# A change to a kernel

A Trainium2 kernel in raw Bass for eight cores. Each change is traced through the code before it is run; then its result is given, and at the end why.

## The inputs

From the reference program:

~~~python
kernel_name = 'mk_macaron_d2_jaxref_r4_1ac6cd'
~~~

The reference program's inputs, by name, type and shape, before any split over the cores:

~~~text
L0_attn_x: float32 [2, 2048, 256]
L0_attn_norm1_w: float32 [256]
L0_attn_norm2_w: float32 [256]
L0_attn_in_proj_w: float32 [1280, 256]
L0_attn_out_proj_w: float32 [256, 256]
L0_attn_fc_w: float32 [1024, 256]
L0_attn_proj_w: float32 [256, 1024]
L0_ffn_gamma: float32 [256]
L0_ffn_beta: float32 [256]
L0_ffn_w_q: float32 [2048, 256]
L0_ffn_keys: float32 [8, 64, 2, 128]
L0_ffn_key_in: float32 [4096, 256]
L0_ffn_key_out: float32 [4096, 256]
L1_attn_wq: float32 [16, 256, 16]
L1_attn_bq: float32 [16, 1, 16]
L1_attn_wk: float32 [16, 256, 16]
L1_attn_bk: float32 [16, 1, 16]
L1_attn_wv: float32 [16, 256, 16]
L1_attn_bv: float32 [16, 1, 16]
L1_attn_wo: float32 [256, 256]
L1_attn_bo: float32 [256]
L1_ffn_gate_W: float32 [256, 8]
L1_ffn_gate_b: float32 [8]
L1_ffn_expert_W: float32 [8, 256, 256]
L1_ffn_expert_b: float32 [8, 256]
~~~

## The kernel

This version passes the check below. Parts that the changes do not touch are left out, as marked.

~~~python
from contextlib import ExitStack
import numpy as np
import concourse.bass as bass
from concourse import mybir
F32 = mybir.dt.float32
F16 = mybir.dt.float16
BF16 = mybir.dt.bfloat16
U32 = mybir.dt.uint32
U16 = mybir.dt.uint16
ALU = mybir.AluOpType
ACT = mybir.ActivationFunctionType
AX_X = mybir.AxisListType.X
P = 128
D = 256
DH = D // P
LN_EPS = 1e-5
def wait_count(eng, sem, count):
    if count > 0:
        eng.wait_ge(sem, count)
# ... lines 20 to 34 left out
    def sb(self, name, shape, dt=F32):
        return self.stack.enter_context(self.nc.sbuf_tensor(f"{self.name}_{name}", shape, dt))
    def ps(self, name, shape, dt=F32):
        return self.stack.enter_context(self.nc.psum_tensor(f"{self.name}_{name}", shape, dt))
    def sem(self, name):
        self.sems.append(self.nc.alloc_semaphore(name=f"{self.name}_{name}"))
        return self.sems[-1]
# ... lines 42 to 53 left out
def row_statistics(c, st, NT, mean, rstd, var_eps=None, x=None, x_in=None):
# ... lines 55 to 61 left out
    def statistics(dve):
# ... lines 63 to 76 left out
        dve.scalar_tensor_tensor(out=w[1][:], in0=w[3][:], scalar=0.25, in1=w[2][:],
                                 op0=ALU.mult, op1=ALU.add).then_inc(var_ready, 1)
# ... lines 79 to 97 left out
def peer_ffn(nc, name, x, st, ident, ident16, NALL, NT, w, yT_dram, keys_dram, x_in=None):
    gamma, beta, w_q, keysT, key_inT, key_out = w
    H, K, NK, KD = 8, 8, 64, 128
    NE = NK * NK
    NJ = NE // P
    JG = 4
    NG = NJ // JG
    HK = H * K
    S = 2 * H * NK
    HM = P // 4
    NB = 4
    MQ = P // 2 // NB
    WS = 4096.0
    KS = 64.0
    PS = 16.0
    RING = 4
    LAG = 3
    LEAD = 4
    with Chip(nc, name) as c:
# ... lines 117 to 134 left out
        with Chip(nc, name + "a") as a:
# ... lines 136 to 139 left out
            RY = 4
# ... lines 141 to 185 left out
            with nc.Block() as block:
# ... lines 187 to 222 left out
                def _(dve):
                    statistics(dve)
                    def y_pair(i, k):
                        wait_count(dve, transposed, i - RY + 1)
                        for a in range(2):
                            t = 2 * i + a
                            ins = dve.tensor_scalar(y[:, i % RY, a, :], tile_of(x, t), mean[:, one(t)], rstd[:, one(t)],
                                                    ALU.subtract, ALU.mult)
                        ins.then_inc(y_ready, 1)
                    def stats_pair(i, k):
                        dve.wait_ge(yT_ready, i + 1)
                        for h in range(DH):
                            st = bst[:, h, i, :]
                            ins = dve.bn_stats(st, yT[:, i % RY, h, :, :].rearrange("p a n -> p (a n)"))
                        ins.then_inc(stats_done, 1)
# ... lines 238 to 250 left out
                    dve.tensor_scalar(rv[:], mv[:, :, 1], 1e-5, None, ALU.add).then_inc(var_ready, 1)
# ... lines 252 to 263 left out
                    dve.tensor_copy(xbias_wide[:], xbias[:].unsqueeze(2).broadcast_to([P, DH, P])).then_inc(affine_ready, 1)
# ... lines 265 to 307 left out
                def _(act):
# ... lines 309 to 324 left out
                    for n, pairs in enumerate(FOLDS):
                        pairs_of(act, FOLDS[n - 1] if n else 2, pairs, yT_pair)
                        act.wait_ge(folded, n + 1)
                        act.activation(wc[:, n // 2, (n % 2) * 512:(n % 2 + 1) * 512], psW[:, n % 2, :],
                                       ACT.Copy).then_inc(fold_copied, 1)
# ... lines 330 to 333 left out
                    for h in range(DH):
                        act.activation(wcp[:, 0, h, :], wc[:, h, :], ACT.Identity, scale=xscale[:, h:h + 1]
                                       ).then_inc(scaled_high, 1)
                    for n in range(2):
                        act.wait_ge(shift_done, n + 1)
                        act.activation(shift_high[:, n * 512:(n + 1) * 512], psW[:, n, :], ACT.Copy, scale=KS)
                        act.activation(shift_wide[:, n * 512:(n + 1) * 512], psW[:, n, :], ACT.Copy, scale=KS
                                       ).then_inc(shift_copied, 1)
        with Chip(nc, name + "b") as b:
            sim = b.sb("sim", [P, S])
            top = b.sb("top", [P, 2 * H, K])
            topi = b.sb("topi", [P, 2 * H, K], U32)
            topf = b.sb("topf", [P, K, 2 * H], F16)
            pairs = b.sb("pairs", [P, H * K * K])
            pair = pairs[:].rearrange("p (h a b) -> p h a b", h=H, a=K)
            hot = pairs[:].bitcast(F16).rearrange("p (k n) -> p k n", k=K)
            best = b.sb("best", [P, K, H])
            pick = b.sb("pick", [P, K, H], U16)
            rank = b.sb("rank", [P, 2, HK], U16)
            ixy = b.sb("ixy", [P, 2, HK], F16)
            upper = b.sb("upper", [P, HK], F16)
            expo = b.sb("expo", [P, K, H])
            ex = b.sb("ex", [P, K, H])
            total = b.sb("total", [P, H])
            inv = b.sb("inv", [P, H])
            wt = b.sb("wt", [P, HK])
# ... lines 360 to 366 stand in the diff
            left = b.sb("left", [P, 2, HM, P], F16)
            right = b.sb("right", [P, 2, 2, HM, NJ], F16)
            A = b.sb("A", [P, 2, NJ, P])
            G = b.sb("G", [P, RING, JG * P])
            GP = b.sb("GP", [P, RING, 2, JG * P], F16)
            neg_ident = b.sb("neg_ident", [P, P], F16)
            BANKS = 3
            psO = b.ps("psO", [P, BANKS, 512])
# ... lines 375 to 377 left out
            psI = psS[:].bitcast(F16)
            sims_done, sim_copied, sim_used = (
                b.sem(n) for n in ("sims_done", "sim_copied", "sim_used"))
            expo_ready, ex_ready, cat_ready, cat_turned, catT_ready = (
                b.sem(n) for n in ("expo_ready", "ex_ready", "cat_ready", "cat_turned", "catT_ready"))
            factors_ready, built, A_ready = b.sem("factors_ready"), b.sem("built"), b.sem("A_ready")
# ... lines 384 to 389 stand in the diff
            out_high, out_low = b.sem("out_high"), b.sem("out_low")
            SPLITS = {(-LEAD, NG - 1): 4, (1 - LEAD, 0): 2, (1 - LEAD, 1): 2, (1 - LEAD, 2): 2,
                      (2 - LEAD, 0): 3, (2 - LEAD, 1): 3}
            assert sum(SPLITS.values()) == PIECES and JG * P == PIECE
            def splits(t, g):
                first = sum(n for at, n in SPLITS.items() if at < (t, g))
                return range(first, first + SPLITS.get((t, g), 0) if SPLIT_KEYS else first)
            def run(eng, step):
                for t in range(-LEAD, NT):
                    step(t, t // 2)
            def has(t):
# ... lines 401 to 406 stand in the diff
                @block.gpsimd
                def _(pool):
                    pool.iota(iota8[:], [[1, K], [0, 2 * HK]], base=0, channel_multiplier=0)
                    pool.iota(iota128[:], [[1, P]], base=0, channel_multiplier=0,
                              allow_small_or_imprecise_dtypes=True).then_inc(consts, 1)
                    def step(t, i, k=None):
                        for g in range(NG):
                            for i in splits(t, g):
                                pool.wait_ge(out_high, i + 1)
                                pool.tensor_tensor(piece_of(keyout, 1, i), G[:, i % RING, :], piece_of(keyout, 0, i),
                                                   ALU.subtract).then_inc(out_low, 1)
                    run(pool, step)
                @block.sync
                def _(sp):
                    def load_out_keys(i):
                        wait_count(sp, out_low, i - RING + 1)
                        src = key_out.rearrange("(c j) d -> c (j d)", j=NJ)
                        sp.dma_start(G[:, i % RING, :], src[:, i * PIECE:(i + 1) * PIECE]).then_inc(out_in[i % RING], 16)
                    def step(t, i, k=None):
                        k = t % 2 if k is None else k
                        u = t + LEAD
                        if has(u) and u >= LEAD:
                            wait_count(sp, o_done, NG * (u - RT + 1))
# ... lines 430 to 441 left out
                @block.tensor
                def _(pe):
                    PASSES = ((0, 0), (0, 1), (1, 0))
                    def experts(t, g, k, i):
                        if g == 0:
# ... lines 447 to 460 stand in the diff
                            pe.wait_ge(neg_ready, 1)
                        pe.wait_ge(high_ready, NG * t + g + 1)
# ... lines 463 to 469 stand in the diff
                            wait_count(pe, x_added, t - 1)
                        for j in range(JG):
                            jj = g * JG + j
                            for n, (gp, kp) in enumerate(PASSES):
                                mm = pe.matmul(psX[:, k, 0:D], GP[:, g % RING, gp, j * P:(j + 1) * P],
                                               keyout[:, kp, jj * D:(jj + 1) * D],
                                               start=(jj == 0 and n == 0), stop=(jj == NJ - 1 and n == 2))
                        mm.then_inc(prod_used, 1)
                    def build(u, q):
                        h = q // (NB // 2)
                        pe.wait_ge(factors_ready, 2 * u + h + 1)
                        wait_count(pe, A_ready, NB * u + q)
                        for n in range(MQ):
                            m = (q * MQ + n) % HM
                            for part in range(2):
                                for s in range(2):
                                    rows = slice(64 * s, 64 * s + 64)
                                    mm = pe.matmul(psA[:, s, n * NJ:(n + 1) * NJ], left[rows, h, m, :],
                                                   right[rows, h, part, m, :], start=(part == 0), stop=(part == 1))
# ... lines 489 to 499 left out
                    def turn(u):
                        pe.wait_ge(cat_ready, u + 1)
                        wait_count(pe, catT_ready, u)
                        wait_count(pe, sim_copied, 2 * min(u - 2 + LEAD, NT))
                        for n in range(NC):
                            mm = pe.transpose(psI[:, n * P:(n + 1) * P], cat[:, n, :, :].rearrange("p s n -> p (s n)"),
                                              ident16[:])
                        mm.then_inc(cat_turned, 1)
                    def step(t, i, k=None):
                        k = t % 2 if k is None else k
                        for g in range(NG):
# ... lines 511 to 513 left out
                                turn(t + 2)
                            if g % 2 == 1 and has(t + 1):
                                build(t + 1, g // 2)
                            if g >= LAG and has(t):
                                combine(t, g - LAG, k)
                            if g < LAG and has(t - 1):
# ... lines 520 to 526 stand in the diff
                    for g in range(NG - LAG, NG):
                        combine(NT - 1, g, 1)
                @block.scalar
                def _(act):
                    def split_high(t, g):
                        for i in splits(t, g):
                            act.wait_ge(out_in[i % RING], 16 * (i // RING + 1))
                            act.activation(piece_of(keyout, 0, i), G[:, i % RING, :], ACT.Copy, scale=KS)
                            act.activation(G[:, i % RING, :], G[:, i % RING, :], ACT.Copy, scale=KS).then_inc(out_high, 1)
                    def high(t, g):
                        act.wait_ge(prod_ready, NG * t + g + 1)
# ... lines 538 to 551 stand in the diff
                            if has(t):
                                act.wait_ge(o_done, NG * t + g + 1)
                                wait_count(act, prod_ready, NG * t + g - RING + 1)
                                act.activation(G[:, g % RING, :], bank(t, g), ACT.Gelu, scale=1 / KS
                                               ).then_inc(gelu_done, 1)
                            if has(before(t, g, 1)[0]):
                                high(*before(t, g, 1))
                            if g == 2 and has(t + 2):
                                v = t + 2
                                act.wait_ge(cat_turned, v + 1)
# ... lines 562 to 570 stand in the diff
                                turned = topf[:].rearrange("p k r -> p r k")
                                act.activation(turned[:, 0:H, :], topi[:, 0:H, :], ACT.Copy, scale=2.0)
                                act.activation(turned[:, H:2 * H, :], topi[:, H:2 * H, :], ACT.Copy).then_inc(topf_ready, 1)
                            if g % 2 == 1 and has(t + 1):
                                q = g // 2
                                act.wait_ge(built, NB * (t + 1) + q + 1)
                                wait_count(act, prod_ready, NG * t)
                                dst = A[:, 1 - k, :, :].rearrange("p j (s m) -> p s j m", s=2)[:, :, :, q * MQ:(q + 1) * MQ]
                                src = psA[:].rearrange("p s (m j) -> p s j m", j=NJ)
                                act.activation(dst, src, ACT.Copy, scale=PS / WS).then_inc(A_ready, 1)
# ... lines 581 to 588 stand in the diff
                    run(act, step)
                    high(NT - 1, NG - 1)
                    low(NT - 1, NG - 2)
                    low(NT - 1, NG - 1)
                @block.vector
                def _(dve):
                    flat = lambda ap: ap.rearrange("p h k -> p (h k)")
                    def product(t, g, k):
                        dve.wait_ge(gelu_done, NG * t + g + 1)
                        if g == 0:
                            dve.wait_ge(A_ready, NB * t + NB)
                        dve.tensor_tensor(bank(t, g), G[:, g % RING, :],
# ... lines 601 to 626 stand in the diff
                                if r % H == 0:
                                    dve.wait_ge(sim_copied, 2 * u + r // H + 1)
                                dve.max(top[:, r, :], sim[:, r * NK:(r + 1) * NK])
                        elif g == 1:
                            dve.drain()
                            for r in range(2 * H):
                                ins = dve.max_index(topi[:, r, :], top[:, r, :], sim[:, r * NK:(r + 1) * NK])
                            ins.then_inc(sim_used, 1)
                            dve.tensor_tensor(pair, top[:, 0:H, :].unsqueeze(3).broadcast_to([P, H, K, K]),
                                              top[:, H:2 * H, :].unsqueeze(2).broadcast_to([P, H, K, K]), ALU.add)
                        elif g == 2:
                            dve.drain()
                            for r in range(H):
                                dve.max(best[:, :, r], pair[:, r, :, :].rearrange("p a b -> p (a b)"))
                        elif g == 3:
                            dve.drain()
                            dve.tensor_tensor(expo[:], best[:], best[:, 0:1, :].broadcast_to([P, K, H]),
                                              ALU.subtract).then_inc(expo_ready, 1)
                            for r in range(H):
                                dve.max_index(pick[:, :, r], best[:, :, r], pair[:, r, :, :].rearrange("p a b -> p (a b)"))
                        elif g == 4:
                            dve.drain()
                            dve.tensor_scalar(rank[:, 0, :], flat(pick[:]), 3, None, ALU.logical_shift_right)
                            dve.tensor_scalar(rank[:, 1, :], flat(pick[:]), K - 1, None, ALU.bitwise_and)
                            dve.drain()
                            dve.tensor_tensor(hot, rank[:].rearrange("p a n -> p (a n)").unsqueeze(1).broadcast_to([P, K, 2 * HK]),
                                              iota8[:], ALU.is_equal)
                        elif g == 5:
                            dve.wait_ge(topf_ready, u + 1)
                            hv = hot.rearrange("p k (a r h) -> p (k a) r h", a=2, h=H)
                            of = topf[:].rearrange("p k (a h) -> p (k a) h", a=2).unsqueeze(2).broadcast_to([P, 2 * K, K, H])
                            dve.tensor_tensor(hv, hv, of, ALU.mult)
                        elif g == 6:
                            for width in (K // 2, K // 4):
                                dve.drain()
                                dve.tensor_tensor(hot[:, 0:width], hot[:, 0:width], hot[:, width:2 * width], ALU.add)
                            dve.drain()
                            dve.tensor_tensor(ixy[:].rearrange("p a n -> p (a n)"), hot[:, 0], hot[:, 1], ALU.add)
                            dve.drain()
                            dve.tensor_scalar(upper[:], ixy[:, 1, :], float(NJ), None, ALU.is_ge)
                        else:
                            twice = lambda ap: ap.unsqueeze(1).broadcast_to([P, 2, HK])
                            dve.wait_ge(ex_ready, u + 1)
                            dve.tensor_reduce(total[:], ex[:].rearrange("p k h -> p h k"), AX_X, ALU.add)
                            dve.drain()
                            wait_count(dve, cat_turned, u)
                            dve.reciprocal(inv[:], total[:])
                            dve.scalar_tensor_tensor(out=cat[:, 0, :, :], in0=twice(ixy[:, 1, :]), scalar=float(NJ),
                                                     in1=twice(ixy[:, 0, :]), op0=ALU.is_ge, op1=ALU.add)
# ... lines 676 to 690 stand in the diff
                        dve.scalar_tensor_tensor(out=xt, in0=psX[:, k, 0:D], scalar=0.5 / (PS * KS), in1=xt,
                                                 op0=ALU.mult, op1=ALU.add).then_inc(x_added, 1)
                    def row_stats(t):
                        dve.bn_stats(st[:, t, :], x[:, t, :])
                    def step(t, i, k=None):
                        k = t % 2 if k is None else k
# ... lines 697 to 708 stand in the diff
                                factors(t + 2, 0, g - 4, k)
                            if g == LAG + 2 and (has(t - 1) or has(t + 3)):
                                dve.drain()
                                if has(t - 1):
                                    row_stats(t - 1)
                            if has(t + 3):
# ... lines 715 to 718 left out
                    add_x(NT - 1, 1)
                    dve.drain()
                    row_stats(NT - 1)
def moe_ffn(nc, name, x, st, ident, NT, w, tokens=None, x_stored=None):
    gate_w, gate_b, expert_w, expert_b = w
    E, KTOP = 8, 2
    SCORE_EPS, W_MIN = 1e-4, 0.1
    KS = 512.0
    PASSES = ((0, 0), (0, 1), (1, 0))
    GT = 4
    NGR = NT // GT
    DUOS = 2 * E // 2
    with Chip(nc, name) as c:
        mean, rstd = c.sb("mean", [P, NT]), c.sb("rstd", [P, NT])
# ... lines 733 to 745 left out
        ex = c.sb("ex", [P, GT, E])
        total = c.sb("total", [P, GT])
# ... lines 748 to 751 left out
        two = c.sb("two", [P, GT, 2])
# ... lines 753 to 761 left out
        w_high, w_split, parts_ready = c.sem("w_high"), c.sem("w_split"), c.sem("parts_ready")
        gate_done, gate_copied = c.sem("gate_done"), c.sem("gate_copied")
        group_done = c.sem("group_done")
        logits_done, diff_ready, ex_ready, comb_ready = (
            c.sem(n) for n in ("logits_done", "diff_ready", "ex_ready", "comb_ready"))
# ... lines 767 to 772 left out
        def has(n):
            return 0 <= n < NGR
# ... lines 775 to 788 left out
        with nc.Block() as block:
            @block.gpsimd
            def _(pool):
                pool.iota(iota[:], [[1, E]], base=0, channel_multiplier=0).then_inc(consts, 1)
                def step(n, k):
                    for half in range(2 if has(n + 1) else 0):
                        pool.wait_ge(turn_copied, turns_before(n + 1) + half + 1)
                        tiles = slice(2 * half, 2 * half + 2)
                        pool.tensor_tensor(yTp[:, 1 - k, 1, tiles, :, :], yT[:, 1 - k, tiles, :, :],
                                           yTp[:, 1 - k, 0, tiles, :, :], ALU.subtract).then_inc(parts_ready, 1)
# ... lines 799 to 811 left out
            def _(pe):
# ... lines 813 to 849 left out
                def duo(n, u, k):
# ... lines 851 to 853 left out
                    if ep == 0:
                        pe.wait_ge(parts_ready, 2 * n + tp + 1)
# ... lines 856 to 879 left out
            def _(act):
# ... lines 881 to 892 left out
                def step(n, k):
# ... lines 894 to 896 left out
                    if n == -1:
                        act.wait_ge(w_in, 16 * (3 + DH))
                        for h in range(DH):
                            act.activation(ewp[:, 0, h, :], ew[:, h, :], ACT.Copy, scale=KS).then_inc(w_high, 1)
                    if has(n):
                        copy_comb(n)
                    if has(n + 1):
# ... lines 904 to 907 left out
                        act.activation(ex[:], diff[:], ACT.Exp).then_inc(ex_ready, 1)
                run(act, step)
            @block.vector
            def _(dve):
                statistics(dve)
                def normalise(n):
                    wait_count(dve, turned, turns_before(n - 1) + 2 if n > 0 else 0)
                    for a in range(GT):
                        t = GT * n + a
                        ins = dve.tensor_scalar(y[:, a, :], tile_of(x, t), mean[:, one(t)], rstd[:, one(t)],
                                                ALU.subtract, ALU.mult)
                    ins.then_inc(y_ready, 1)
# ... lines 920 to 927 left out
                def route_weights(n, k, piece):
                    wide = lambda ap: ap.unsqueeze(2).broadcast_to([P, GT, E])
                    if piece == 0:
                        dve.wait_ge(ex_ready, n + 1)
# ... lines 932 to 958 left out
                def combine(n, u, k):
                    ep, tp = u % (E // 2), u // (E // 2)
                    for q in range(2):
# ... lines 962 to 965 left out
                        for a in range(2):
                            ta = 2 * tp + a
                            xt = tile_of(x, GT * n + ta)
                            ins = dve.scalar_tensor_tensor(out=xt, in0=psY[:, u % 2, a, q * D:(q + 1) * D],
                                                           scalar=comb[:, k, ta, e:e + 1], in1=xt,
                                                           op0=ALU.mult, op1=ALU.add)
                    ins.then_inc(duo_used, 1)
                def add_bias(n, half):
# ... lines 974 to 977 left out
                    dve.tensor_tensor(xt, psB[:], xt, ALU.add).then_inc(bias_added, 1)
                dve.wait_ge(consts, 1)
                def step(n, k):
                    if n == -1:
                        normalise(0)
                        for h in range(DH):
                            dve.wait_ge(w_high, h + 1)
                            dve.scalar_tensor_tensor(out=ewp[:, 1, h, :], in0=ew[:, h, :], scalar=KS, in1=ewp[:, 0, h, :],
                                                     op0=ALU.mult, op1=ALU.subtract).then_inc(w_split, 1)
                        dve.tensor_scalar(eb[:], eb[:], KS, None, ALU.mult).then_inc(w_split, 1)
# ... lines 988 to 1013 left out
def recurrent_block(nc, name, x, st, ident, NT, SEQ, w):
    norm1, norm2, in_projT, out_projT, fcT, projT = w
    HD = 16
# ... lines 1017 to 1023 left out
    KS = 512.0
# ... lines 1025 to 1027 left out
    with Chip(nc, name) as c:
# ... lines 1029 to 1057 left out
        ms, root2, r2, r2t = (c.sb(n, [P, GT]) for n in ("ms", "root2", "r2", "r2t"))
# ... lines 1059 to 1062 left out
        PR = 3
# ... lines 1064 to 1083 left out
        def before(n, uses):
            return sum(uses(e) for e in range(-2, n))
# ... lines 1086 to 1109 left out
        with nc.Block() as block:
# ... lines 1111 to 1234 left out
            def _(act):
# ... lines 1236 to 1239 left out
                def copy_turned(dst, parts, base, half):
                    cols = slice(2 * half * P, 2 * (half + 1) * P)
                    src = psT[:].rearrange("p (h n) -> p h n", h=DH)
                    act.wait_ge(turned, base + half + 1)
                    act.activation(dst[:, :, cols], src, ACT.Copy)
                    act.activation(parts[:, 0, :, cols], src, ACT.Copy).then_inc(turn_copied, 1)
                def mean_square(n):
# ... lines 1247 to 1252 left out
                    act.activation(root2[:], ms[:], ACT.Sqrt, bias=r_eps[:], scale=1.0 / D).then_inc(root2_ready, 1)
                def hid_parts_high(n, m):
                    act.wait_ge(emptied, fc_base(n) + m + 1)
                    act.activation(hidp[:, 0, m, :], hid[:, m, :], ACT.Copy).then_inc(hid_high, 1)
# ... lines 1257 to 1261 left out
                def in_weights_high(hh):
                    act.wait_ge(w_scaled, hh + 1)
                    act.activation(wip[:, 0, hh, :], wi[:, hh, :], ACT.Copy, scale=KS).then_inc(w_high, 1)
                def step(n, k):
# ... lines 1266 to 1269 left out
                    if runs(n + 1):
                        wait_count(act, mixed_ready, n)
                        for m in range(TILES_P):
                            act.wait_ge(filled, proj_base(n) + m + 1)
                            dst = FIVE[1 - k][:, m // DH, m % DH, :]
                            src = psR[:, (proj_base(n) + m) % PR, :]
                            part = "qkvag"[m // DH]
                            if part in "qv":
                                ins = act.activation(dst, src, ACT.Copy, scale=1 / KS)
                            elif part == "k":
                                ins = act.activation(dst, src, ACT.Tanh, scale=1 / KS)
                            elif part == "a":
                                ins = act.activation(dst, src, ACT.Sigmoid, bias=two_bias[:], scale=1 / KS)
                            else:
                                ins = act.activation(dst, src, ACT.Sigmoid, scale=1 / KS)
                            ins.then_inc(emptied, 1)
# ... lines 1286 to 1296 left out
                    if runs(n - 1):
# ... lines 1298 to 1302 left out
                        for m in range(MF):
                            act.wait_ge(filled, fc_base(n) + m + 1)
                            act.activation(hid[:, m, :], psR[:, (fc_base(n) + m) % PR, :], ACT.Silu, scale=1 / KS).then_inc(emptied, 1)
# ... lines 1306 to 1308 left out
                    if n == -1:
                        act.wait_ge(w_scaled, DH + 1)
                        for w, parts in REST:
                            act.activation(parts[:, 0, :, :], w, ACT.Copy, scale=KS).then_inc(w_high, 1)
                run(act, step)
            @block.vector
            def _(dve):
# ... lines 1316 to 1321 left out
                dve.tensor_scalar(t1[:], t3[:], 1e-6, None, ALU.add).then_inc(sq1_ready, 1)
# ... lines 1323 to 1333 left out
                def in_weights_low(hh):
                    dve.wait_ge(w_high, hh + 1)
                    dve.scalar_tensor_tensor(out=wip[:, 1, hh, :], in0=wi[:, hh, :], scalar=KS, in1=wip[:, 0, hh, :],
                                             op0=ALU.mult, op1=ALU.subtract).then_inc(weights_ready, 1)
# ... lines 1338 to 1345 left out
                def normalise(n):
                    wait_count(dve, turned, turns_h1(n - 3) + 2 if n > 0 else 0)
                    for b in range(GT):
                        t = GT * n + b
                        ins = dve.tensor_scalar(y[:, b, :], tile_of(x, t), mean[:, one(t)], scale1[:, one(t)],
                                                ALU.subtract, ALU.mult)
                    ins.then_inc(y_ready, 1)
                def second_norm(n):
# ... lines 1354 to 1358 left out
                    for b in range(GT):
                        ins = dve.tensor_scalar(h2[:, b, :], x1[:, b, :], r2[:, b:b + 1], None, ALU.mult)
                    ins.then_inc(h2_ready, 1)
# ... lines 1362 to 1367 left out
                def recurrence(n, parity):
# ... lines 1369 to 1410 left out
                    dve.tensor_tensor(mixed[:], acc[:], v, ALU.add).then_inc(mixed_ready, 1)
                def finish(n):
# ... lines 1413 to 1415 left out
                    dve.scalar_tensor_tensor(out=xs, in0=psM[:].rearrange("p a n -> p (a n)"), scalar=RES / KS, in1=xs,
                                             op0=ALU.mult, op1=ALU.add).then_inc(mlp_added, 1)
                def first_residual(n):
# ... lines 1419 to 1425 left out
                    dve.scalar_tensor_tensor(out=x1f, in0=psX[:].rearrange("p a n -> p (a n)"), scalar=RES, in1=x1f,
                                             op0=ALU.mult, op1=ALU.add).then_inc(x1_ready, 1)
# ... lines 1428 to 1431 left out
                def split_rest(e):
                    w, parts = REST[e]
                    dve.wait_ge(w_high, DH + e + 1)
                    dve.scalar_tensor_tensor(out=parts[:, 1, :, :], in0=w, scalar=KS, in1=parts[:, 0, :, :],
                                             op0=ALU.mult, op1=ALU.subtract).then_inc(weights_ready, 1)
# ... lines 1437 to 1471 left out
def attention(nc, name, x, st, ident, identb, NB, NOWN, w, q_dram, k_dram, max_dram):
    wqk, bqk, wv, bv, woT, bo = w
    NH, HD = 16, 16
    NT = NB + NOWN
# ... lines 1476 to 1483 left out
    SCALE = float(1.0 / np.sqrt(HD))
    KB = 4
    ST = NOWN
    VC = 32
    GT = 4
    NG = NT // GT
# ... lines 1490 to 1492 left out
    with Chip(nc, name) as c:
        vaug = c.sb("vaug", [P, NH, NB, HD + 1])
        att = c.sb("att", [P, NH, ST, HD])
        with Chip(nc, name + "a") as a:
# ... lines 1497 to 1519 left out
            with nc.Block() as block:
# ... lines 1521 to 1524 left out
                def _(sp):
# ... lines 1526 to 1534 left out
                    for k in range(2):
                        sp.wait_ge(stored[k], 16 * 3 * DH * len(range(k, NG, 2)))
                @block.vector
                def _(dve):
                    statistics(dve)
                    def normalise(g):
                        wait_count(dve, turned, 2 * (g - 1))
                        for q in range(GT):
                            t = g * GT + q
                            ins = dve.tensor_scalar(y[:, g % 2, q, :], x[:, t, :], mean[:, one(t)], rstd[:, one(t)],
                                                    ALU.subtract, ALU.mult)
                        ins.then_inc(y_ready, 1)
                    def values(g):
                        wide = lambda ap: ap.rearrange("p (n e) -> p n e", n=NH)
                        dve.wait_ge(v_done, g + 1)
                        for t in range(GT):
                            ins = dve.tensor_tensor(vaug[:, :, GT * g + t, 0:HD],
                                                    wide(psV[:, t // 2, (t % 2) * D:(t % 2 + 1) * D]),
                                                    wide(bv_sb[:]), ALU.add)
                        ins.then_inc(v_copied, 1)
# ... lines 1555 to 1628 left out
        with Chip(nc, name + "b") as u_:
# ... lines 1630 to 1640 left out
            inv = u_.sb("inv", [P, ST])
# ... lines 1642 to 1663 left out
            with nc.Block() as block:
# ... lines 1665 to 1753 left out
                def _(act):
                    for n in steps:
                        for t in range(ST):
                            if runs(n):
                                wait_count(act, pv_done, ST * n + t - RP + 1)
                                for kb in range(KB):
                                    at = NB * n + KB * t + kb
                                    act.wait_ge(keys_done, at + 1)
                                    act.activation(pt[:, (ST * n + t) % RP, kb, :], psE[:, at % 3, :], ACT.Exp,
                                                   scale=SCALE).then_inc(exp_ready, 1)
                            if t == 1 and runs(n - 1):
                                act.wait_ge(pv_done, ST * n)
                                wait_count(act, o_turned, n - 1)
                                act.activation(oS[:], psO[:], ACT.Copy).then_inc(o_copied, 1)
                @block.vector
                def _(dve):
                    dve.wait_ge(consts, 1)
                    part_of = lambda j: mcat[:, j * ST:(j + 1) * ST]
                    def maxima(v):
# ... lines 1773 to 1783 left out
                        dve.tensor_tensor(part_of(2), mr[:], part_of(1), ALU.subtract).then_inc(m_ready, 1)
                    for n in steps:
                        for t in range(ST):
# ... lines 1787 to 1800 left out
                            if t == T_OUT and runs(n - 1):
# ... lines 1802 to 1804 left out
                                dve.tensor_reduce(osum[:], ov[:, :, 0:HD + 1, :], AX_X, ALU.add).then_inc(slot_read, 1)
# ... lines 1806 to 1810 left out
        with Chip(nc, name + "c") as o:
# ... lines 1812 to 1818 left out
            with nc.Block() as block:
# ... lines 1820 to 1824 left out
                def _(dve):
# ... lines 1826 to 1832 left out
                    for t in range(ST):
                        dve.wait_ge(projected, t + 1)
                        xt = x[:, NB + t, :]
                        dve.tensor_tensor(xt, psY[:, t % 2, 0:D], xt, ALU.add).then_inc(added, 1)
# ... lines 1837 to 1904 left out
def build(nc, a, out, q_dram, k_dram, max_dram, yT_dram, keys_dram):
    tokens = out.rearrange("(t p) d -> p t d", p=P)
    x_in = a["x"].rearrange("(t p) d -> p t d", p=P)
    NALL, NB, NOWN = x_in.shape[1], SEQ // P, tokens.shape[1]
# ... lines 1909 to 1925 left out
def kernel(L0_attn_x, L0_attn_norm1_w, L0_attn_norm2_w, L0_attn_in_proj_w, L0_attn_out_proj_w, L0_attn_fc_w,
# ... lines 1927 to 1931 left out
    weights = {
# ... lines 1933 to 1943 left out
    weights = {n: np.ascontiguousarray(v) for n, v in weights.items()}
# ... lines 1945 to 1966 left out
~~~

## The check

Each version is built for the chip and then run in the instruction-level simulator with its race detector on. The run must end, and the outputs must be finite and agree with the reference within bounds. A version can fail by a data race, a semaphore race, a deadlock, NaN or inf, wrong values, a read of memory that it has not written, or a refusal by the build. The simulator fills memory that was never written with NaN and refuses most reads of bytes that still belong to an earlier tile.

## Change 1, to the kernel above

~~~diff
--- before.py
+++ after.py
@@ -360,7 +360,7 @@
             NC = 4
             RUN = 4
             cat = b.sb("cat", [P, NC, 2, HK], F16)
-            catT = b.sb("catT", [P, 2, NC, P // 2, RUN], F16)
+            catT = b.sb("catT", [P, 2, 2, NC, HM, RUN], F16)
             iota8 = b.sb("iota8", [P, K, 2 * HK], U16)
             iota128 = b.sb("iota128", [P, P], F16)
             spot = b.sb("spot", [P, HM, NJ], F16)
@@ -384,6 +384,7 @@
             o_done, gelu_done, prod_ready, prod_used, x_added = (
                 b.sem(n) for n in ("o_done", "gelu_done", "prod_ready", "prod_used", "x_added"))
             high_ready, rest_ready, parts_ready = b.sem("high_ready"), b.sem("rest_ready"), b.sem("parts_ready")
+            vec_parts_ready = b.sem("vec_parts_ready")
             neg_ready, topf_ready = b.sem("neg_ready"), b.sem("topf_ready")
             consts = b.sem("consts")
             out_in = [b.sem(f"out_in{k}") for k in range(RING)]
@@ -401,6 +402,13 @@
                 return 0 <= t < NT
             def bank(t, g):
                 return psO[:, (NG * t + g) % BANKS, :]
+            VEC_LOWS = (1, 2, 4, 5)
+            LOWS = tuple(g for g in range(NG) if g not in VEC_LOWS)
+            def wait_parts(eng, t, g):
+                if g in VEC_LOWS:
+                    eng.wait_ge(vec_parts_ready, len(VEC_LOWS) * t + VEC_LOWS.index(g) + 1)
+                else:
+                    eng.wait_ge(parts_ready, len(LOWS) * t + LOWS.index(g) + 1)
             def before(t, g, back):
                 return divmod(NG * t + g - back, NG)
             with nc.Block() as block:
@@ -447,14 +455,15 @@
                             pe.wait_ge(y_in[t % RT], 16 * (t // RT + 1))
                         if t == 0 and g == 0 and not SPLIT_KEYS:
                             pe.wait_ge(keys_there, 16 * len(KEYS))
-                        wait_count(pe, parts_ready, NG * t + g + 1 - BANKS)
+                        if has(before(t, g, BANKS)[0]):
+                            wait_parts(pe, *before(t, g, BANKS))
                         for j in range(JG):
                             for h in range(DH):
                                 at = h * NE + (g * JG + j) * P
                                 for n, (kp, yp) in enumerate(PASSES):
                                     mm = pe.matmul(bank(t, g)[:, j * P:(j + 1) * P], keyin[:, kp, at:at + P],
                                                    yTp[:, t % RT, yp, h, :], start=(j == 0 and h == 0 and n == 0),
-                                                   stop=False, skip_group_check=True)
+                                                   stop=(g in VEC_LOWS and n == 2), skip_group_check=True)
                         mm.then_inc(o_done, 1)
                     def subtract(t, g):
                         if t == 0 and g == 0:
@@ -463,7 +472,7 @@
                         pe.matmul(bank(t, g), neg_ident[:], GP[:, g % RING, 0, :], start=False, stop=True,
                                   skip_group_check=True).then_inc(rest_ready, 1)
                     def combine(t, g, k):
-                        pe.wait_ge(parts_ready, NG * t + g + 1)
+                        wait_parts(pe, t, g)
                         if t == 0 and g == 0 and SPLIT_KEYS:
                             pe.wait_ge(out_low, PIECES)
                         if g == 0:
@@ -520,7 +529,7 @@
                                 combine(t - 1, NG - LAG + g, 1 - k)
                             if g in (3, 5) and has(t + LEAD):
                                 similarities(t + LEAD, g // 5)
-                            if has(before(t, g, 1)[0]):
+                            if has(before(t, g, 1)[0]) and before(t, g, 1)[1] in LOWS:
                                 subtract(*before(t, g, 1))
                     run(pe, step)
                     subtract(NT - 1, NG - 1)
@@ -538,14 +547,14 @@
                         wait_count(act, prod_used, NG * t + g - RING + 1)
                         act.activation(GP[:, g % RING, 0, :], bank(t, g), ACT.Copy).then_inc(high_ready, 1)
                     def low(t, g):
-                        act.wait_ge(rest_ready, NG * t + g + 1)
+                        act.wait_ge(rest_ready, len(LOWS) * t + LOWS.index(g) + 1)
                         act.activation(GP[:, g % RING, 1, :], bank(t, g), ACT.Copy).then_inc(parts_ready, 1)
                     def step(t, i, k=None):
                         k = t % 2 if k is None else k
                         u = t + LEAD
                         for g in range(NG):
                             split_high(t, g)
-                            if has(before(t, g, 2)[0]):
+                            if has(before(t, g, 2)[0]) and before(t, g, 2)[1] in LOWS:
                                 low(*before(t, g, 2))
                             if t == 0 and g == 0 and SPLIT_KEYS:
                                 act.wait_ge(out_low, PIECES)
@@ -562,9 +571,10 @@
                                 wait_count(act, factors_ready, 2 * v - 2)
                                 for s in range(2):
                                     src = psI[64 * s:64 * s + 64, 0:NC * P].rearrange("p (n s m) -> p n s m", n=NC, s=2)
-                                    ins = act.activation(catT[64 * s:64 * s + 64, k, :, :, :],
-                                                         src[:, :, s, :].unsqueeze(3).broadcast_to([64, NC, P // 2, RUN]),
-                                                         ACT.Copy)
+                                    for h in range(2):
+                                        ins = act.activation(catT[64 * s:64 * s + 64, k, h, :, :, :],
+                                                             src[:, :, s, h * HM:(h + 1) * HM].unsqueeze(3)
+                                                             .broadcast_to([64, NC, HM, RUN]), ACT.Copy)
                                 ins.then_inc(catT_ready, 1)
                             if g == 3 and has(t + 3):
                                 act.wait_ge(sim_used, t + 4)
@@ -581,8 +591,8 @@
                             if g == 6 and has(t + 3):
                                 act.wait_ge(expo_ready, t + 4)
                                 act.activation(ex[:], expo[:], ACT.Exp, scale=1 / KS).then_inc(ex_ready, 1)
-                            if g in (4, 6) and has(u):
-                                half = g // 6
+                            if g in (4, 7) and has(u):
+                                half = g // 7
                                 act.wait_ge(sims_done, 2 * u + half + 1)
                                 wait_count(act, sim_used, u)
                                 act.activation(sim[:, half * 512:(half + 1) * 512], psS[:], ACT.Copy).then_inc(sim_copied, 1)
@@ -601,26 +611,26 @@
                                           A[:, k, g * JG:(g + 1) * JG, :].rearrange("p j n -> p (j n)"),
                                           ALU.mult).then_inc(prod_ready, 1)
                     def factors(u, h, stage, k):
-                        ms = slice(h * HM, (h + 1) * HM)
                         def cells(ap):
                             return ap.rearrange("p m (c r) -> p m c r", r=RUN)
                         def count(width):
                             return (iota128[:, 0:width].rearrange("p (c r) -> p c r", r=RUN).unsqueeze(1)
                                     .broadcast_to([P, HM, width // RUN, RUN]))
                         def row(n, width):
-                            return catT[:, k, n, ms, :].unsqueeze(2).broadcast_to([P, HM, width // RUN, RUN])
+                            return catT[:, k, h, n, :, :].unsqueeze(2).broadcast_to([P, HM, width // RUN, RUN])
                         if stage == 0:
                             dve.wait_ge(catT_ready, u + 1)
                             wait_count(dve, built, NB * (u - 1) + (NB // 2) * (h + 1))
                             dve.tensor_tensor(cells(left[:, h]), count(P), row(0, P), ALU.is_equal)
                         elif stage == 1:
                             dve.tensor_tensor(cells(spot[:]), count(NJ), row(1, NJ), ALU.is_equal)
-                        elif stage == 2:
+                        else:
                             dve.drain()
-                            dve.tensor_tensor(cells(right[:, h, 1]), cells(spot[:]), row(3, NJ), ALU.mult)
-                        else:
-                            dve.tensor_tensor(cells(right[:, h, 0]), cells(spot[:]), row(2, NJ), ALU.mult
-                                              ).then_inc(factors_ready, 1)
+                            C = NJ // RUN
+                            once = cells(spot[:]).unsqueeze(1).broadcast_to([P, 2, HM, C, RUN])
+                            weights = catT[:, k, h, 2:4, :, :].unsqueeze(3).broadcast_to([P, 2, HM, C, RUN])
+                            dve.tensor_tensor(right[:, h].rearrange("p n m (c r) -> p n m c r", r=RUN), once, weights,
+                                              ALU.mult).then_inc(factors_ready, 1)
                     def picks(u, g):
                         if g == 0:
                             for r in range(2 * H):
@@ -676,15 +686,20 @@
                             dve.scalar_tensor_tensor(out=cat[:, 1, :, :], in0=twice(upper[:]), scalar=-float(NJ),
                                                      in1=twice(ixy[:, 1, :]), op0=ALU.mult, op1=ALU.add)
                             dve.drain()
-                            weighted = lambda out: dve.scalar_tensor_tensor(
-                                out=out, in0=ex[:], scalar=WS, in1=inv[:].unsqueeze(1).broadcast_to([P, K, H]),
-                                op0=ALU.mult, op1=ALU.mult)
-                            weighted(wt[:].rearrange("p (k h) -> p k h", h=H))
-                            for n in range(2):
-                                weighted(cat[:, 2, n, :].rearrange("p (k h) -> p k h", h=H))
+                            dve.scalar_tensor_tensor(
+                                out=wt[:].rearrange("p (k h) -> p k h", h=H), in0=ex[:], scalar=WS,
+                                in1=inv[:].unsqueeze(1).broadcast_to([P, K, H]), op0=ALU.mult, op1=ALU.mult)
+                            dve.scalar_tensor_tensor(
+                                out=cat[:, 2, :, :].rearrange("p n (k h) -> p n k h", h=H), scalar=WS, op0=ALU.mult, op1=ALU.mult,
+                                in0=ex[:].unsqueeze(1).broadcast_to([P, 2, K, H]),
+                                in1=inv[:].unsqueeze(1).unsqueeze(1).broadcast_to([P, 2, K, H]))
                             dve.drain()
                             dve.tensor_tensor(cat[:, 3, :, :], twice(wt[:]), cat[:, 2, :, :], ALU.subtract
                                               ).then_inc(cat_ready, 1)
+                    def low(t, g):
+                        dve.wait_ge(high_ready, NG * t + g + 1)
+                        dve.tensor_tensor(GP[:, g % RING, 1, :], bank(t, g), GP[:, g % RING, 0, :], ALU.subtract
+                                          ).then_inc(vec_parts_ready, 1)
                     def add_x(t, k):
                         dve.wait_ge(prod_used, NG * t + NG)
                         xt = tile_of(x, t)
@@ -697,12 +712,10 @@
                         for g in range(NG):
                             if g == LAG + 1 and has(t - 1):
                                 add_x(t - 1, 1 - k)
-                            if g == 3 and has(t + 1):
-                                factors(t + 1, 1, 3, 1 - k)
-                            if g == 7 and has(t + 2):
-                                factors(t + 2, 0, 3, k)
                             if has(t):
                                 product(t, g, k)
+                                if g - 1 in VEC_LOWS:
+                                    low(t, g - 1)
                             if g < 3 and has(t + 1):
                                 factors(t + 1, 1, g, 1 - k)
                             if 4 <= g < 7 and has(t + 2):
~~~

### Trace

1. Hunks in diff order.
 - `catT` goes from [P,2,NC,64,RUN] to [P,2,2,NC,HM,RUN], with a half index outside NC.
 - New semaphore `vec_parts_ready`.
 - `VEC_LOWS=(1,2,4,5)`, `LOWS=(0,3,6,7)`, `wait_parts`.
 - `experts`: bank wait through `wait_parts`, and new `stop` flags on psO.
 - `combine`: `wait_parts`.
 - PE `subtract` only for LOWS.
 - ACT `low` only for LOWS, with a new `rest_ready` count.
 - The catT copy becomes four activations.
 - Second-half `sim` copy moves from g=6 to g=7.
 - `factors`: stages 2 and 3 are merged, with 5-rank operands.
 - `cat[:,2]` is written by one instruction.
 - New DVE `low`.
 - Stage-3 calls removed; DVE `low(t, g - 1)` follows `product`.

2. Constants: NK=64, NE=4096, NJ=32, NG=8, HM=32, BANKS=3, RING=4, LAG=3. catT holds 2·4·64·4 = 2048 fp16 elements before and 2·2·4·32·4 = 2048 after, so space is unchanged.

3. Counts of `vec_parts_ready`. DVE calls `low(t, g-1)` at g=2,3,5,6, giving g'=1,2,4,5. At t=0 the values are 1,2,3,4, and at t=1 g'=1 gives 5. `wait_parts` asks 4t+index+1, which matches. ACT calls `low(*before(t,g,2))` at steps 2 and 5, then 0 and 1 of the next t, for g'=0,3,6,7, giving 4t+1..4t+4. The tail calls `low(NT-1,6)` and `low(NT-1,7)`, both in LOWS. `rest_ready` grows once per `subtract`, whose tail call is g=7, also in LOWS. The counts agree.

4. Does a bank get rewritten too early? `experts(t,g)` reuses the bank of (t,g-3). At (0,0), `before` gives divmod(-3,8)=(-1,5), so there is no wait. At (0,4) it waits for (0,1), vec count 1, after DVE has read the bank. At (1,0) it waits for (0,5), vec count 4. For (0,3) the wait is parts count 1, the ACT low. Each bank's last reader signals before the new write.

5. Do ACT and DVE meet in a bank? DVE `low` first does `dve.wait_ge(high_ready, NG * t + g + 1)`, which fires when ACT's read of that bank is complete. ACT's gelu read precedes `product` through `gelu_done`. PE no longer touches a VEC bank between `experts` and the next `experts`. The bank data came from `product` on the same DVE; that write reached `prod_ready`, ACT waited on it, and `high_ready` came back, so this read needs no drain.

6. GP slots. DVE `low` writes GP[g%4,1], last read by `combine(t,g-4)`. ACT `high` waits `prod_used >= NG*t+g-3`, that combine's count, before signalling `high_ready`. The new write is therefore ordered transitively. `combine` reads part 0 as well; its `vec_parts_ready` wait implies `high_ready`. Subtraction to fp16 gives the same residual as the negative-identity matmul followed by a copy. Operands are one PSUM fp32, one SBUF fp16, and SBUF output: within the one-PSUM-input limit.

7. Flags. For g in VEC_LOWS, `stop` is true at every n==2, so h=1 and later j follow a stop with start=False. The Trainium skill's PSUM page says `last_mm` has no observable effect and the bits stay set until a `first_mm`. The sole start at j=0,h=0,n=0 clears the bank; each later 128-column slice overwrites first, then adds. Group checking is suppressed by `skip_group_check=True` on the same call. For LOWS, stop remains false until `subtract`.

8. Could the DVE wait form a cycle? DVE (t,g) needs gelu(t,g), then high(t,g-1). ACT at (t,g) issues gelu before high. High needs prod_ready(t,g-1), from the previous DVE step, and combine(t,g-5), at PE step g-2. That combine needs parts(t,g-5), made by DVE at step g-4 or ACT at g-3. PE experts(t,g) needs parts(t,g-3): DVE step g-2 or ACT step g-1. ACT low(t,g-2) needs subtract at PE (t,g-1), which needs high from ACT (t,g-1). Every edge points to an earlier position.

9. The moved sim copy. g=4 gives half 0, g=7 gives half 1. It waits `sims_done` from PE step 5 and `sim_used >= u`, from DVE (t,1). DVE reads this half at (t+1,0), and `turn(t+2)` in the next step asks for tiles through t+3, copied by (t-1,7). The exact g of `turn` and the body of `similarities` are left out; any position in step t follows ACT (t-1,7). The count order 2u+1, 2u+2 is kept.

10. catT copy. dst [64,NC,HM,RUN] for s,h; source `src[:, :, s, h*HM:(h+1)*HM]` is [64,4,32] broadcast by 4. All four (s,h) blocks are written. The increment sits on the last; ACT's queue is strict FIFO per the Trainium skill. Overwrite of slot k waits `factors_ready >= 2v-2`, both halves of tile v-2. With v=2 that is 2, correct.

11. `factors` stages. DVE calls stages 0,1,2 at g=0,1,2 and at g=4,5,6, so `else` means stage 2. Its `drain` covers spot from stage 1. `right[:, h]` is [P,2,HM,NJ]; weights 2:4 map row 2 to part 0 and row 3 to part 1, as before. One `factors_ready` per half remains. Rewriting right is guarded by stage 0's `built` wait. Spot is rewritten at g=5 after the read at g=2 on the same in-order DVE; in the passing version the last reader was even closer, at g=3, with the same stage-1 writer. The `built` wait in stage 0 also orders it: PE's build of half 1 for the last half would need factors_ready. Correction: stage 0 for (t+2,0) waits built 4(t+1)+2, half 0 only, so it proves nothing here. The drains in `picks` at g=2, 3 and 4 carry the order where `has(t + 3)` holds; otherwise `low(t, 4)` at g=5 first waits for `high_ready`, which follows `product(t, 4)`, issued after that read.

12. Are the 5-rank operands legal? The Trainium skill names a layout of three 3-D patterns for tensor_tensor. Output is contiguous: one free dim. `once` reduces to [0,2],[1,1024]. `weights`: n step is HM·RUN=128, m step 4 count 32, so n and m merge to [4,64],[0,8],[1,4], three free dims. In the old layout n step was 256 and would not merge. Whether the builder merges is not printed; the patterns fit if it does. This is the main residual doubt.

13. The `cat[:,2]` write: out [P,2,8,8], in0 ex broadcast, in1 inv broadcast; at most three free dims. wt and cat are drained before the subtraction. The `cat_turned` wait stands earlier in the branch. One more semaphore is small, though the total is not printed.

14. No fault follows from the printed lines. The riskiest new access is DVE reading `bank(t, g)` while ACT and PE share the banks, closed by `dve.wait_ge(high_ready, NG * t + g + 1)` and by `wait_parts(pe, *before(t, g, BANKS))`. The forecast is a pass, with a build refusal over the 5-rank multiply as the leading alternative.

Verdict before the run: it passes the check (chance of passing: 82 in 100).

### Result

The version was refused by the build.

~~~text
AssertionError: scalar_tensor_tensor: in1 lowers to [[8, 128], [0, 2], [0, 8], [1, 8]], which has 3 free dimensions of more than one element; the compiler back end takes at most two besides the partition dimension (contiguous dimensions merge: slice or rearrange the operand so that they do, or issue one scalar_tensor_tensor per outer index) (the compiler back end: "ScalarTensorTensor instruction requires 2D or 3D inputs")
  line 731, in _: run(dve, step)
  line 400, in run: step(t, t // 2)
  line 728, in step: picks(t + 3, g)
  line 692, in picks: dve.scalar_tensor_tensor(
~~~

## Trying a fix

The message names `in1` of a `scalar_tensor_tensor` in `picks`, lowered to `[[8, 128], [0, 2], [0, 8], [1, 8]]`. The pair `[8, 128]` is the partition dimension of `inv`. The twice-unsqueezed broadcast to `[P, 2, K, H]` adds a zero step over 2, a zero step over `K` = 8 and a unit step over `H` = 8: three free dimensions, where this instruction takes two. The same call's `in0` merges `K` and `H` of `ex`, so it fits. The change set this off by folding the loop over `n` into one write of `cat[:, 2, :, :]`. Step 13 of the trace counted three dimensions but accepted them. A repair must give `inv` at most two, so each half gets its own instruction, which needs no extra `drain`. The other printed `scalar_tensor_tensor` writes of `cat` use `twice`, with two free dimensions.

~~~diff
--- before.py
+++ after.py
@@ -690,8 +690,8 @@
                                 out=wt[:].rearrange("p (k h) -> p k h", h=H), in0=ex[:], scalar=WS,
                                 in1=inv[:].unsqueeze(1).broadcast_to([P, K, H]), op0=ALU.mult, op1=ALU.mult)
-                            dve.scalar_tensor_tensor(
-                                out=cat[:, 2, :, :].rearrange("p n (k h) -> p n k h", h=H), scalar=WS, op0=ALU.mult, op1=ALU.mult,
-                                in0=ex[:].unsqueeze(1).broadcast_to([P, 2, K, H]),
-                                in1=inv[:].unsqueeze(1).unsqueeze(1).broadcast_to([P, 2, K, H]))
+                            for n in range(2):
+                                dve.scalar_tensor_tensor(
+                                    out=cat[:, 2, n, :].rearrange("p (k h) -> p k h", h=H), in0=ex[:], scalar=WS,
+                                    in1=inv[:].unsqueeze(1).broadcast_to([P, K, H]), op0=ALU.mult, op1=ALU.mult)
                             dve.drain()
                             dve.tensor_tensor(cat[:, 3, :, :], twice(wt[:]), cat[:, 2, :, :], ALU.subtract
~~~

With `n` outside the instruction, `inv` lowers to a zero step over 8 and a unit step over 8, the form that already passed. Both halves are written before the existing `drain`; no count or space changes. The build stopped before reaching the merged multiply in `factors`, whose `weights` operand needs three free dimensions after merging. The printed `tensor_tensor` with `of` already uses three, so that should build. The new vector `low` is the other untested part. Chance of passing: 81 in 100.

The patched version passed the check.

The run confirms the two-call form; the patched version was not run on a chip. The patch cures the fault and adds no wait or `drain`. It gives up only the single write of both halves of `cat[:, 2]`. The forecast calls `low` "the other untested part", but the four `catT` activations, the moved `sim` copy and the new `stop` flags were untested too. All passed together, and no run tested one alone.

## Why change 1 failed

The rule comes from the build's message: an operand of `scalar_tensor_tensor` may keep at most two free dimensions of more than one element after contiguous ones merge. Two neighbouring step-0 dimensions were not merged. Before change 1, `weighted(...)` ran once per `n`, and `broadcast_to([P, K, H])` kept `inv` within that limit.

On a chip. The build refuses this version, so no program exists and nothing reaches a chip.

The trace in hindsight. Step 13 closed "at most three free dims" as harmless. Three is the number that step 12 had taken from the layout of `tensor_tensor`, and step 13 never wrote out the steps of `inv`, the one operand of that call with no contiguous pair to merge. The replaced `for n in range(2)` loop, one call per outer index, was a visible hint.

Step 12 put the main doubt on the merged multiply in `factors`. The patched version leaves that multiply as change 1 wrote it and passes, so its three free dimensions are accepted for `tensor_tensor`. Step 14 ranked a build refusal second but tied it to that multiply, not to the instruction refused.

To carry over. When per-index `scalar_tensor_tensor` calls are merged into one through broadcasts, write each operand as [step, count] pairs, merge the contiguous ones, and count the free dimensions of more than one element against that instruction's own limit of two. The limit of `tensor_tensor` does not carry over, and two neighbouring step-0 dimensions should not be assumed to merge.
